# Finer pieces for the last step: the final two units on the second input are loaded, transposed and multiplied in ten pieces across the SP, Vector and Tensor engines

A Trainium2 kernel in raw Bass, reviewed for correctness before it was run.

## The reference

~~~python
import numpy as np
import jax
import jax.numpy as jnp
def _softmax(x, axis=-1):
    return jax.nn.softmax(x, axis=axis)
def _gelu(x):
    return jax.nn.gelu(x, approximate=True)
def _silu(x):
    return jax.nn.silu(x)
def _sigmoid(x):
    return jax.nn.sigmoid(x)
def _layernorm(x, axis=-1, eps=1e-05):
    m = jnp.mean(x, axis=axis, keepdims=True)
    v = jnp.var(x, axis=axis, keepdims=True)
    return (x - m) / jnp.sqrt(v + eps)
def _scatter_add(tgt, idx, src, axis=0):
    return tgt.at[idx].add(src)
def _segment_sum(src, seg, n):
    return jax.ops.segment_sum(src, seg, n)
kernel_name = 'mk_rec_standalone_d1_rec_r8_c40a51'
def setup_inputs(seed: int=0):
    np.random.seed(seed)
    _w = jnp.asarray
    def _rec_inputs():
        import jax
        import jax.numpy as jnp
        _rk = jax.random.key(seed)
        r_wfts = jax.random.uniform(jax.random.fold_in(_rk, 1), (1024, 5120), jnp.float32, 0.0, 1)
        r_bfts = jax.random.uniform(jax.random.fold_in(_rk, 2), (1024, 5120), jnp.float32, 0.0, 1)
        r_stm = jax.random.uniform(jax.random.fold_in(_rk, 3), (1024, 1), jnp.float32, 0.0, 0.999707)
        return (r_wfts, r_bfts, r_stm)
    r_wfts, r_bfts, r_stm = _rec_inputs()
    def _L0_rec_setup():
        import jax, jax.numpy as jnp
        import numpy as np
        NUM_FEATURES = 5120
        key = jax.random.key(seed)
        ks = jax.random.split(key, 9)
        B = 512
        wfts = jax.random.uniform(ks[0], (B, NUM_FEATURES), dtype=jnp.float32)
        bfts = jax.random.uniform(ks[1], (B, NUM_FEATURES), dtype=jnp.float32)
        stm = jax.random.uniform(ks[2], (B, 1), dtype=jnp.float32)
        s_ft = 1.0 / np.sqrt(NUM_FEATURES)
        ft_w = jax.random.uniform(ks[3], (4, NUM_FEATURES), jnp.float32, -s_ft, s_ft)
        ft_b = jax.random.uniform(ks[4], (4,), jnp.float32, -s_ft, s_ft)
        s1 = 1.0 / np.sqrt(8.0)
        l1_w = jax.random.uniform(ks[5], (8, 8), jnp.float32, -s1, s1)
        l1_b = jax.random.uniform(ks[6], (8,), jnp.float32, -s1, s1)
        l2_w = jax.random.uniform(ks[7], (1, 8), jnp.float32, -s1, s1)
        l2_b = jax.random.uniform(ks[8], (1,), jnp.float32, -s1, s1)
        return {'wfts': wfts, 'bfts': bfts, 'stm': stm, 'ft_w': ft_w, 'ft_b': ft_b, 'l1_w': l1_w, 'l1_b': l1_b, 'l2_w': l2_w, 'l2_b': l2_b}
    _L0_rec_all = _L0_rec_setup()
    _L0_rec_in = {k: v for k, v in _L0_rec_all.items() if k in ('ft_w', 'ft_b', 'l1_w', 'l1_b', 'l2_w', 'l2_b')}
    del _L0_rec_all
    return {'r_wfts': r_wfts, 'r_bfts': r_bfts, 'r_stm': r_stm, 'L0_rec_ft_w': _L0_rec_in['ft_w'], 'L0_rec_ft_b': _L0_rec_in['ft_b'], 'L0_rec_l1_w': _L0_rec_in['l1_w'], 'L0_rec_l1_b': _L0_rec_in['l1_b'], 'L0_rec_l2_w': _L0_rec_in['l2_w'], 'L0_rec_l2_b': _L0_rec_in['l2_b']}
def reference(r_wfts, r_bfts, r_stm, L0_rec_ft_w, L0_rec_ft_b, L0_rec_l1_w, L0_rec_l1_b, L0_rec_l2_w, L0_rec_l2_b):
    import jax
    import jax.numpy as jnp
    def _L0_rec_ref(wfts, bfts, stm, ft_w, ft_b, l1_w, l1_b, l2_w, l2_b):
        import jax, jax.numpy as jnp
        import numpy as np
        NUM_FEATURES = 5120
        w = jnp.einsum('bf,of->bo', wfts, ft_w) + ft_b
        b = jnp.einsum('bf,of->bo', bfts, ft_w) + ft_b
        acc = stm * jnp.concatenate([w, b], axis=1) + (1.0 - stm) * jnp.concatenate([b, w], axis=1)
        l1_x = jnp.clip(acc, 0.0, 1.0)
        l2_x = jnp.clip(jnp.einsum('bi,oi->bo', l1_x, l1_w) + l1_b, 0.0, 1.0)
        return jnp.einsum('bi,oi->bo', l2_x, l2_w) + l2_b
    y = _L0_rec_ref(r_wfts, r_bfts, r_stm, L0_rec_ft_w, L0_rec_ft_b, L0_rec_l1_w, L0_rec_l1_b, L0_rec_l2_w, L0_rec_l2_b)
    return y
_drawn_inputs = setup_inputs
def setup_inputs(seed=0):
    import zlib
    import numpy as np
    out = dict(_drawn_inputs(seed))
    spreads = {}
    factors = {'r_stm': 3.029, 'L0_rec_ft_b': 59.301}
    for name, (base, spread) in spreads.items():
        noise = np.random.default_rng([zlib.crc32(name.encode()), seed]).standard_normal(out[name].shape)
        drawn = base * np.exp(spread * noise) if base else spread * noise
        out[name] = jnp.asarray(drawn.astype(out[name].dtype))
    for name, factor in factors.items():
        out[name] = (out[name] * factor).astype(out[name].dtype)
    return out
~~~

## The kernel before

This version passed the check below.

~~~python
from contextlib import ExitStack
import numpy as np
import concourse.bass as bass
from concourse import mybir
from concourse.alu_op_type import AluOpType as ALU
F32 = mybir.dt.float32
P = 128
Q = 32
NQ = P // Q
ROWS, FEATURES = 1024, 5120
TILES = ROWS // P
OUT1 = 4
HID = 2 * OUT1
N = TILES * Q
CHUNKS = 8
UNIT_F = FEATURES // CHUNKS
BLOCKS = UNIT_F // Q
SIDES = 2
HALF_T = TILES // 2
STEP_CHUNKS = 2
STEP_UNITS = STEP_CHUNKS * SIDES
STEPS = CHUNKS // STEP_CHUNKS
UNITS = CHUNKS * SIDES
T_SLOTS = 2
TAIL = [(0, 8, 0, TILES), (8, 4, 0, TILES), (12, 4, 0, TILES), (16, 4, 0, HALF_T), (16, 4, HALF_T, HALF_T)]
GROUPS = NQ
GN = N // GROUPS
PAIRS = GROUPS * NQ
C_SEL, C_MASK, C_OFF, C_REST, C_L2W, C_L2B, C_END = np.cumsum([0, Q, PAIRS, 1, 1, 1, 1]).tolist()
R_SIGN, R_EYE, R_L1W, R_STM, R_FTB, R_L1B, R_END = np.cumsum([0, P, HID, P, N, Q, P]).tolist()
def lay_out_parameters(stm, ft_b, l1_w, l1_b, l2_w, l2_b):
    p = np.arange(P)
    second = p % HID >= OUT1
    cols = np.zeros((P, C_END), np.float32)
    cols[p, C_SEL + p % Q] = 1
    cols[p, C_MASK + p // HID] = 1
    cols[:, C_OFF] = second
    cols[:, C_REST] = ~second
    cols[:, C_L2W] = np.tile(l2_w[0], PAIRS)
    cols[:, C_L2B] = l2_b[0]
    rows = np.zeros((HID, R_END), np.float32)
    rows[p % Q // HID, R_SIGN + p] = np.where(second, -1, 1)
    rows[np.arange(HID), R_EYE + np.arange(HID)] = 1
    rows[:, R_L1W:R_L1W + P] = np.tile(l1_w, (1, PAIRS))
    rows[:NQ, R_STM:R_STM + N] = stm.reshape(TILES, NQ, Q).transpose(1, 0, 2).reshape(NQ, N)
    rows[0, R_FTB:R_FTB + Q] = np.tile(ft_b, Q // OUT1)
    rows[0, R_L1B:R_L1B + P] = np.tile(l1_b, PAIRS)
    return cols, rows
def evaluate(nc, wfts, bfts, ft_w, param_cols, param_rows, out):
    feats = [x.rearrange("(t p) f -> p t f", p=P) for x in (wfts, bfts)]
    with ExitStack() as ctx:
        def sb(name, shape):
            return ctx.enter_context(nc.sbuf_tensor(name, shape, F32))
        def ps(name, shape):
            return ctx.enter_context(nc.psum_tensor(name, shape, F32))
        def sem(name):
            return ctx.enter_context(nc.semaphore(name))
        raw = [sb(f"raw{u}", [P, TILES, UNIT_F]) for u in range(STEP_UNITS)]
        turned = [sb(f"turned{t}", [P, BLOCKS, TILES, Q]) for t in range(T_SLOTS)]
        w_rows = sb("w_rows", [Q, BLOCKS, Q])
        w_cols = sb("w_cols", [Q, BLOCKS, CHUNKS, OUT1])
        w_diag = [sb(f"w_diag{s}", [P, BLOCKS, NQ, 2, OUT1]) for s in range(STEP_CHUNKS)]
        cols = sb("cols", [P, C_END])
        rows = sb("rows", [HID, R_END])
        zero_row = sb("zero_row", [1, Q])
        one_row = sb("one_row", [1, N])
        mix = [sb(f"mix{s}", [P, N]) for s in range(SIDES)]
        l1_diag = sb("l1_diag", [P, PAIRS, HID])
        l2_diag = sb("l2_diag", [P, PAIRS])
        mixed = [sb(f"mixed{s}", [P, N]) for s in range(SIDES)]
        x1 = sb("x1", [P, GN])
        x2 = sb("x2", [P, GN])
        y_out = sb("y_out", [PAIRS, GN])
        acc = [ps(f"acc{s}", [P, 512]) for s in range(SIDES)]
        p_stm = ps("p_stm", [P, 512])
        p_l1w = ps("p_l1w", [P, 512])
        p_x1 = ps("p_x1", [P, 512])
        p_x2 = ps("p_x2", [P, 512])
        p_y = ps("p_y", [P, 512])
        loaded = [sem(f"loaded{h}") for h in range(2 * STEP_UNITS)]
        tail_loaded = [sem(f"tail_loaded{i}") for i in range(len(TAIL))]
        w_in = sem("w_in")
        rows_in = sem("rows_in")
        cols_in = sem("cols_in")
        rows_set = sem("rows_set")
        diag_zeroed = sem("diag_zeroed")
        w_turned = sem("w_turned")
        w_ready = sem("w_ready")
        halves_turned = sem("halves_turned")
        t_free = sem("t_free")
        b_summed = sem("b_summed")
        stm_spread = sem("stm_spread")
        l1_turned = sem("l1_turned")
        mix_ready = sem("mix_ready")
        l1_ready = sem("l1_ready")
        l2_ready = sem("l2_ready")
        w_mixed = sem("w_mixed")
        b_mixed = sem("b_mixed")
        x1_sum = sem("x1_sum")
        x1_ready = sem("x1_ready")
        x2_sum = sem("x2_sum")
        x2_ready = sem("x2_ready")
        y_sum = sem("y_sum")
        y_ready = sem("y_ready")
        stored = sem("stored")
        block = ctx.enter_context(nc.Block())
        @block.sync
        def _(sp):
            def load(step, u, first, blocks, tile, tiles):
                side, chunk = u // STEP_CHUNKS, step * STEP_CHUNKS + u % STEP_CHUNKS
                return sp.dma_start(raw[u][:, tile:tile + tiles, first * Q:(first + blocks) * Q],
                                    feats[side][:, tile:tile + tiles, bass.ds(chunk * UNIT_F + first * Q, blocks * Q)])
            def load_half(step, h):
                load(step, h // 2, 0, BLOCKS, h % 2 * HALF_T, HALF_T).then_inc(loaded[h], 16)
            for h in range(2 * STEP_UNITS):
                load_half(0, h)
                if h == 0:
                    sp.dma_start(w_rows[:].rearrange("p b f -> p (b f)"),
                                 ft_w.rearrange("o (c f) -> c o f", c=CHUNKS)).then_inc(w_in, 16)
                    sp.dma_start(rows[:], param_rows).then_inc(rows_in, 16)
                    sp.dma_start(cols[:], param_cols).then_inc(cols_in, 16)
            with sp.Fori(1, STEPS - 1) as step:
                for h in range(2 * STEP_UNITS):
                    sp.wait_ge(halves_turned, step * (2 * STEP_UNITS) + (h + 1 - 2 * STEP_UNITS))
                    load_half(step, h)
            turned_before = 2 * STEP_UNITS * (STEPS - 2)
            for h in range(2 * (STEP_UNITS - 1)):
                sp.wait_ge(halves_turned, turned_before + h + 1)
                load_half(STEPS - 1, h)
            sp.wait_ge(halves_turned, turned_before + 2 * STEP_UNITS)
            for i, piece in enumerate(TAIL):
                load(STEPS - 1, STEP_UNITS - 1, *piece).then_inc(tail_loaded[i], 16)
            sp.wait_ge(y_ready, 1)
            sp.dma_start(out.rearrange("(a b r) o -> b a (r o)", a=TILES // GROUPS, r=Q),
                         y_out[:].rearrange("b (a r) -> b a r", r=Q)).then_inc(stored, 16)
            sp.wait_ge(stored, 16)
        @block.gpsimd
        def _(pool):
            nc.gpsimd.memset(zero_row[:], 0.0).then_inc(rows_set, 1)
            nc.gpsimd.memset(one_row[:], 1.0).then_inc(rows_set, 1)
            for s in range(STEP_CHUNKS):
                nc.gpsimd.memset(w_diag[s][:], 0.0).then_inc(diag_zeroed, 1)
        @block.scalar
        def _(act):
            def lay_out(chunk, s):
                for q in range(NQ):
                    for twice in range(2):
                        last = nc.scalar.copy(w_diag[s][q * Q:(q + 1) * Q, :, q, twice, :],
                                              w_cols[:, :, bass.ds(chunk, 1), :].rearrange("p b a o -> p b (a o)"))
                    last.then_inc(w_ready, 1)
            act.wait_ge(diag_zeroed, STEP_CHUNKS)
            act.wait_ge(w_turned, 1)
            for s in range(STEP_CHUNKS):
                lay_out(s, s)
            with act.Fori(1, STEPS) as step:
                for s in range(STEP_CHUNKS):
                    act.wait_ge(t_free, step * STEP_UNITS + (T_SLOTS + STEP_CHUNKS + s + 1 - STEP_UNITS))
                    lay_out(step * STEP_CHUNKS + s, s)
        @block.vector
        def _(dve):
            dve.wait_ge(w_in, 16)
            nc.vector.transpose(w_cols[:].rearrange("p b c o -> p (b c o)"),
                                w_rows[:].rearrange("p b f -> p (b f)")).then_inc(w_turned, 1)
            dve.wait_ge(cols_in, 16)
            dve.wait_ge(stm_spread, 1)
            nc.vector.tensor_scalar(mix[0][:], p_stm[:, 0:N], cols[:, C_OFF:C_OFF + 1], None,
                                    ALU.add).then_inc(mix_ready, 1)
            nc.vector.tensor_scalar(mix[1][:], p_stm[:, 0:N], -1.0, cols[:, C_REST:C_REST + 1],
                                    ALU.mult, ALU.add).then_inc(mix_ready, 1)
            mask = cols[:, C_MASK:C_MASK + PAIRS]
            dve.wait_ge(l1_turned, 1)
            nc.vector.tensor_tensor(l1_diag[:], mask.rearrange("p (g a) -> p g a", a=1).broadcast_to([P, PAIRS, HID]),
                                    p_l1w[:, 0:HID].rearrange("p (a h) -> p a h", a=1).broadcast_to([P, PAIRS, HID]),
                                    ALU.mult).then_inc(l1_ready, 1)
            nc.vector.tensor_scalar(l2_diag[:], mask, cols[:, C_L2W:C_L2W + 1], None, ALU.mult).then_inc(l2_ready, 1)
            def turn(u, first, blocks, tile, tiles):
                src = raw[u][:, tile:tile + tiles, first * Q:(first + blocks) * Q]
                dst = turned[u % T_SLOTS][:, first:first + blocks, tile:tile + tiles]
                return nc.vector.transpose(dst.rearrange("p b t r -> p t b r"),
                                           src.rearrange("p t (b f) -> p t b f", f=Q))
            def turn_unit(step, u):
                dve.wait_ge(t_free, step * STEP_UNITS + (u + 1))
                for half in range(2):
                    dve.wait_ge(loaded[2 * u + half], step * 16 + 16)
                    turn(u, 0, BLOCKS, half * HALF_T, HALF_T).then_inc(halves_turned, 1)
            with dve.Fori(0, STEPS - 1) as step:
                for u in range(STEP_UNITS):
                    turn_unit(step, u)
            for u in range(STEP_UNITS - 1):
                turn_unit(STEPS - 1, u)
            dve.wait_ge(t_free, T_SLOTS + UNITS - STEP_CHUNKS)
            dve.wait_ge(mix_ready, 2)
            nc.vector.tensor_tensor(mixed[0][:], acc[0][:, 0:N], mix[0][:], ALU.mult).then_inc(w_mixed, 1)
            dve.wait_ge(t_free, UNITS)
            for i, piece in enumerate(TAIL):
                dve.wait_ge(tail_loaded[i], 16)
                turn(STEP_UNITS - 1, *piece).then_inc(halves_turned, 1)
            dve.wait_ge(b_summed, 1)
            nc.vector.tensor_tensor(mixed[1][:], acc[1][:, 0:N], mix[1][:], ALU.mult).then_inc(b_mixed, 1)
            dve.wait_ge(x1_sum, 1)
            nc.vector.tensor_scalar(x1[:], p_x1[:, 0:GN], 0.0, 1.0, ALU.max, ALU.min).then_inc(x1_ready, 1)
            dve.wait_ge(x2_sum, 1)
            nc.vector.tensor_scalar(x2[:], p_x2[:, 0:GN], 0.0, 1.0, ALU.max, ALU.min).then_inc(x2_ready, 1)
            dve.wait_ge(y_sum, 1)
            nc.vector.tensor_scalar(y_out[:], p_y[0:PAIRS, 0:GN], cols[0:PAIRS, C_L2B:C_L2B + 1], None, ALU.add).then_inc(y_ready, 1)
        @block.tensor
        def _(pe):
            pe.wait_ge(rows_set, 2)
            pe.wait_ge(rows_in, 16)
            for side in range(SIDES):
                for j in range(NQ):
                    bias = nc.tensor.matmul(acc[side][j * Q:(j + 1) * Q, 0:N], rows[0:1, R_FTB:R_FTB + Q] if j == 0 else zero_row[:],
                                            one_row[:], start=True, stop=False)
                    if side == SIDES - 1 and j < T_SLOTS:
                        bias.then_inc(t_free, 1)
            nc.tensor.matmul(p_stm[:, 0:N], rows[0:NQ, R_SIGN:R_SIGN + P], rows[0:NQ, R_STM:R_STM + N],
                             start=True, stop=True).then_inc(stm_spread, 1)
            nc.tensor.matmul(p_l1w[:, 0:HID], rows[:, R_L1W:R_L1W + P], rows[:, R_EYE:R_EYE + HID],
                             start=True, stop=True).then_inc(l1_turned, 1)
            nc.tensor.matmul(p_x2[:, 0:GN], rows[0:1, R_L1B:R_L1B + P], one_row[:, 0:GN], start=True, stop=False)
            def multiply(u, first, blocks, tile, tiles, stop=False):
                side, s = u // STEP_CHUNKS, u % STEP_CHUNKS
                for b in range(first, first + blocks):
                    j = b % NQ
                    last = nc.tensor.matmul(
                        acc[side][j * Q:(j + 1) * Q, tile * Q:(tile + tiles) * Q],
                        w_diag[s][:, b].rearrange("p q a o -> p (q a o)"),
                        turned[u % T_SLOTS][:, b, tile:tile + tiles].rearrange("p t r -> p (t r)"),
                        start=False, stop=stop and b >= BLOCKS - NQ)
                return last
            def multiply_unit(step, u, stop=False):
                if u < STEP_CHUNKS:
                    pe.wait_ge(w_ready, step * (NQ * STEP_CHUNKS) + NQ * (u + 1))
                pe.wait_ge(halves_turned, step * (2 * STEP_UNITS) + 2 * (u + 1))
                multiply(u, 0, BLOCKS, 0, TILES, stop).then_inc(t_free, 1)
            with pe.Fori(0, STEPS - 1) as step:
                for u in range(STEP_UNITS):
                    multiply_unit(step, u)
            for u in range(STEP_UNITS - 1):
                multiply_unit(STEPS - 1, u, stop=u == STEP_CHUNKS - 1)
            def add_groups(side):
                for g in range(GROUPS):
                    last = nc.tensor.matmul(p_x1[g * Q:(g + 1) * Q, 0:GN], cols[:, C_SEL:C_SEL + Q],
                                            mixed[side][:].rearrange("p (a g r) -> p g a r", g=GROUPS, r=Q)[:, g], start=side == 0, stop=side == 1)
                return last
            pe.wait_ge(w_mixed, 1)
            pe.wait_ge(cols_in, 16)
            add_groups(0)
            for i, piece in enumerate(TAIL):
                pe.wait_ge(halves_turned, 2 * (UNITS - 1) + i + 1)
                last = multiply(STEP_UNITS - 1, *piece, stop=i == len(TAIL) - 1)
            last.then_inc(b_summed, 1)
            pe.wait_ge(b_mixed, 1)
            add_groups(1).then_inc(x1_sum, 1)
            pe.wait_ge(l1_ready, 1)
            pe.wait_ge(x1_ready, 1)
            nc.tensor.matmul(p_x2[:, 0:GN], l1_diag[:].rearrange("p g h -> p (g h)"), x1[:],
                             start=False, stop=True).then_inc(x2_sum, 1)
            pe.wait_ge(l2_ready, 1)
            pe.wait_ge(x2_ready, 1)
            nc.tensor.matmul(p_y[0:PAIRS, 0:GN], l2_diag[:], x2[:], start=True, stop=True).then_inc(y_sum, 1)
def kernel(r_wfts, r_bfts, r_stm, L0_rec_ft_w, L0_rec_ft_b, L0_rec_l1_w, L0_rec_l1_b, L0_rec_l2_w, L0_rec_l2_b):
    import concourse.bacc as bacc
    from concourse.bass_utils import run_bass_kernel_spmd
    nc = bacc.Bacc("TRN2", target_bir_lowering=False, num_devices=1)
    small = [np.asarray(x) for x in (r_stm, L0_rec_ft_b, L0_rec_l1_w, L0_rec_l1_b, L0_rec_l2_w, L0_rec_l2_b)]
    cols, rows = lay_out_parameters(*small)
    arrays = {"wfts": np.asarray(r_wfts), "bfts": np.asarray(r_bfts), "ft_w": np.asarray(L0_rec_ft_w),
              "param_cols": cols, "param_rows": rows}
    args = [nc.dram_tensor(name, a.shape, mybir.dt.from_np(a.dtype), kind="ExternalInput").ap()
            for name, a in arrays.items()]
    out = nc.dram_tensor("out", (ROWS, 1), F32, kind="ExternalOutput").ap()
    evaluate(nc, *args, out)
    return run_bass_kernel_spmd(nc, [arrays], core_ids=[0]).results[0]["out"]
~~~

## The change

The last loads decide when the kernel can finish, so the change cuts the work after the final bytes arrive. Instead of splitting only the last unit into five pieces, `TAIL` now names a unit per piece and covers the last two units (3 pieces, then 7), ending in pieces of two row tiles. The first-side product `mixed[0]` moves to just before piece 1, and its group sums to just before piece 3, so both fill time in which the engines would wait for data. Loads, transposes and multiplies all walk the same list with their own semaphore thresholds.

~~~diff
--- before.py
+++ after.py
@@ -21,9 +21,11 @@
 STEP_UNITS = STEP_CHUNKS * SIDES
 STEPS = CHUNKS // STEP_CHUNKS
 UNITS = CHUNKS * SIDES
 T_SLOTS = 2
-TAIL = [(0, 8, 0, TILES), (8, 4, 0, TILES), (12, 4, 0, TILES), (16, 4, 0, HALF_T), (16, 4, HALF_T, HALF_T)]
+TAIL = ([(2, first, blocks, 0, TILES) for first, blocks in ((0, 10), (10, 5), (15, 5))]
+        + [(3, first, 4, 0, TILES) for first in (0, 4, 8, 12)]
+        + [(3, 16, 4, tile, tiles) for tile, tiles in ((0, 4), (4, 2), (6, 2))])
 GROUPS = NQ
 GN = N // GROUPS
 PAIRS = GROUPS * NQ
 C_SEL, C_MASK, C_OFF, C_REST, C_L2W, C_L2B, C_END = np.cumsum([0, Q, PAIRS, 1, 1, 1, 1]).tolist()
@@ -123,14 +125,14 @@
                 for h in range(2 * STEP_UNITS):
                     sp.wait_ge(halves_turned, step * (2 * STEP_UNITS) + (h + 1 - 2 * STEP_UNITS))
                     load_half(step, h)
             turned_before = 2 * STEP_UNITS * (STEPS - 2)
-            for h in range(2 * (STEP_UNITS - 1)):
+            for h in range(2 * STEP_CHUNKS):
                 sp.wait_ge(halves_turned, turned_before + h + 1)
                 load_half(STEPS - 1, h)
-            sp.wait_ge(halves_turned, turned_before + 2 * STEP_UNITS)
             for i, piece in enumerate(TAIL):
-                load(STEPS - 1, STEP_UNITS - 1, *piece).then_inc(tail_loaded[i], 16)
+                sp.wait_ge(halves_turned, turned_before + 2 * (piece[0] + 1))
+                load(STEPS - 1, *piece).then_inc(tail_loaded[i], 16)
             sp.wait_ge(y_ready, 1)
             sp.dma_start(out.rearrange("(a b r) o -> b a (r o)", a=TILES // GROUPS, r=Q),
                          y_out[:].rearrange("b (a r) -> b a r", r=Q)).then_inc(stored, 16)
             sp.wait_ge(stored, 16)
@@ -185,17 +187,18 @@
                     turn(u, 0, BLOCKS, half * HALF_T, HALF_T).then_inc(halves_turned, 1)
             with dve.Fori(0, STEPS - 1) as step:
                 for u in range(STEP_UNITS):
                     turn_unit(step, u)
-            for u in range(STEP_UNITS - 1):
+            for u in range(STEP_CHUNKS):
                 turn_unit(STEPS - 1, u)
-            dve.wait_ge(t_free, T_SLOTS + UNITS - STEP_CHUNKS)
-            dve.wait_ge(mix_ready, 2)
-            nc.vector.tensor_tensor(mixed[0][:], acc[0][:, 0:N], mix[0][:], ALU.mult).then_inc(w_mixed, 1)
-            dve.wait_ge(t_free, UNITS)
-            for i, piece in enumerate(TAIL):
+            for i, (u, *part) in enumerate(TAIL):
+                dve.wait_ge(t_free, STEP_UNITS * (STEPS - 1) + u + 1)
+                if i == 1:
+                    dve.wait_ge(t_free, T_SLOTS + UNITS - STEP_CHUNKS)
+                    dve.wait_ge(mix_ready, 2)
+                    nc.vector.tensor_tensor(mixed[0][:], acc[0][:, 0:N], mix[0][:], ALU.mult).then_inc(w_mixed, 1)
                 dve.wait_ge(tail_loaded[i], 16)
-                turn(STEP_UNITS - 1, *piece).then_inc(halves_turned, 1)
+                turn(u, *part).then_inc(halves_turned, 1)
             dve.wait_ge(b_summed, 1)
             nc.vector.tensor_tensor(mixed[1][:], acc[1][:, 0:N], mix[1][:], ALU.mult).then_inc(b_mixed, 1)
             dve.wait_ge(x1_sum, 1)
             nc.vector.tensor_scalar(x1[:], p_x1[:, 0:GN], 0.0, 1.0, ALU.max, ALU.min).then_inc(x1_ready, 1)
@@ -235,21 +238,22 @@
                 multiply(u, 0, BLOCKS, 0, TILES, stop).then_inc(t_free, 1)
             with pe.Fori(0, STEPS - 1) as step:
                 for u in range(STEP_UNITS):
                     multiply_unit(step, u)
-            for u in range(STEP_UNITS - 1):
+            for u in range(STEP_CHUNKS):
                 multiply_unit(STEPS - 1, u, stop=u == STEP_CHUNKS - 1)
             def add_groups(side):
                 for g in range(GROUPS):
                     last = nc.tensor.matmul(p_x1[g * Q:(g + 1) * Q, 0:GN], cols[:, C_SEL:C_SEL + Q],
                                             mixed[side][:].rearrange("p (a g r) -> p g a r", g=GROUPS, r=Q)[:, g], start=side == 0, stop=side == 1)
                 return last
-            pe.wait_ge(w_mixed, 1)
-            pe.wait_ge(cols_in, 16)
-            add_groups(0)
             for i, piece in enumerate(TAIL):
-                pe.wait_ge(halves_turned, 2 * (UNITS - 1) + i + 1)
-                last = multiply(STEP_UNITS - 1, *piece, stop=i == len(TAIL) - 1)
+                if i == 3:
+                    pe.wait_ge(w_mixed, 1)
+                    pe.wait_ge(cols_in, 16)
+                    add_groups(0)
+                pe.wait_ge(halves_turned, 2 * (UNITS - STEP_CHUNKS) + i + 1)
+                last = multiply(*piece, stop=i == len(TAIL) - 1)
             last.then_inc(b_summed, 1)
             pe.wait_ge(b_mixed, 1)
             add_groups(1).then_inc(x1_sum, 1)
             pe.wait_ge(l1_ready, 1)
~~~

## The check

The check is the build for the chip, then a run in the instruction-level simulator with its race detector on. The run must end, and the outputs must be finite and agree with the reference within bounds. The ways it can end:

A. it passes
B. a data race: two accesses to the same memory (SBUF, PSUM or DRAM) that nothing orders, a PSUM bank conflict among them
C. a semaphore race: a wait that different increments can meet, or an increment or clear that is not ordered with a wait and can change what the wait sees
D. deadlock or hang: instructions wait on each other for ever, whether the build finds the cycle, the simulator stops, or the run times out
E. NaN or inf turns up in an output or on the way
F. wrong values: finite, but they differ from the reference by more than the check allows
G. a read of memory that was never written or still holds another tile's data, or an access out of bounds
H. the build refuses the kernel: no space, an operand or instruction that the hardware rules do not allow, or a check of the builder such as low-precision accumulation
I. the chip stops the program with an error

## The review, before the run

The constants are TILES=8, BLOCKS=20, STEPS=4, STEP_UNITS=4, UNITS=16 and T_SLOTS=2. Units 0 to 11 run in loops, 12 and 13 as full units, and 14 and 15 as `TAIL` pieces 0 to 9.

**Coverage.** Unit u=2 has blocks 0-9, 10-14 and 15-19 over all tiles. Unit u=3 has blocks 0-15 in fours over all tiles, then blocks 16-19 over tiles 0-3, 4-5 and 6-7. Every block and tile appears once. The tuple order (u, first, blocks, tile, tiles) matches `load(STEPS - 1, *piece)`, `turn(u, *part)` and `multiply(*piece, ...)`. In `load`, u=2 and u=3 give side 1 and chunks 6 and 7.

**`turned` slots against `t_free`.** PE adds 2 at the bias matmuls and 1 for each of units 0 to 13, so the final value is 16; the pieces add none.
- `STEP_UNITS * (STEPS - 1) + u + 1` is 15 for u=2, which means unit 12 has been multiplied and slot 0 is free.
- For u=3 it is 16, which means unit 13 is done and slot 1 is free.
- No wait exceeds 16, so none is unreachable.

**`acc[0]` read.** At `i == 1`, `T_SLOTS + UNITS - STEP_CHUNKS` is 16. Unit 13 is the last side-0 unit, so the sum is complete. PE then writes only `acc[1]`, `p_x1`, `p_x2` and `p_y`, which are other banks, because each [P, 512] fp32 tensor fills one 2 KiB bank.

**`halves_turned`.** Units 0 to 13 give 28 increments, and the pieces bring 29 to 38. PE waits for `2 * (UNITS - STEP_CHUNKS) + i + 1`, which is 29 to 38. All increments come from DVE in program order, so each threshold identifies one piece.

**`raw` reuse.** `turned_before` is 16. SP waits for 17 to 20 before reloading units 0 and 1. Its piece waits `turned_before + 2 * (piece[0] + 1)` are 22 and 24, exactly the ends of step 2's units 2 and 3. Reloads therefore follow the last reads.

**Load semaphores.** `tail_loaded` is sized by `len(TAIL)`, giving ten semaphores, each raised once to 16. `loaded[0..3]` reach 64 and `loaded[4..7]` reach 48, which are the largest values waited for. About 42 semaphores are used.

**Overlap inside a buffer.** DMA fills a later piece of `raw[u]` while DVE reads an earlier one, and DVE writes later blocks or tiles of `turned` while PE reads earlier ones. The rectangles are disjoint. The old list already had column and tile splits.

**Deadlock.** DVE at piece 1 needs unit 13's multiply, which needs only `halves_turned` 28. PE at `i == 3` needs `w_mixed`, which DVE raises before piece 1's transpose. PE's pieces 0 to 2 do not depend on `add_groups(0)`. There is no cycle.

**`w_diag`.** ACT's last layouts wait for `t_free` 13 and 14, when units 10 and 11 are finished. PE waits for `w_ready` at units 12 and 13, and units 14 and 15 reuse those weights. Nothing overwrites them.

**PSUM accumulation.** The bias matmuls start each quadrant over columns 0:256, and all pieces use `start=False`. `add_groups(0)` starts `p_x1` in another bank, so it clears no bits of `acc[1]`; the PSUM page of the Trainium skill limits that clearing to the bank and quadrants written.

The last piece sets `stop` only on columns 192:256, where the old one did so on 128:256. The same page says that flag has no observable hardware effect, and the partial-column pattern already passed. `b_summed` sits on PE's last matmul before DVE reads `acc[1]`.

**Shapes.** Five-block and two-tile transposes stay 32 wide with four-dimensional patterns as before. A 64-column matmul is ordinary. Accumulation order within each quadrant is still by block, so the numerics are unchanged.

**Least trust:** the `turned[1]` pieces for blocks 16-19, where strided DVE writes interleave with PE reads, together with the narrower `stop` range. Both extend a form that already passed.

Chances: A 94%, B 2%, C 1%, D 1%, E 0.3%, F 0.7%, G 0.4%, H 0.5%, I 0.1%.
Forecast: A.

## The result

The version passed the check.

## An earlier try

An earlier version of this change failed with a data race:

~~~text
PsumBankConflict: PSUM bank conflict (core 0): PE WRITE(acc1) and the earlier DVE READ(acc1) both use PSUM bank 1, partitions 0-31, and nothing orders them: the earlier instruction is DVE instruction #45 and engine PE is only synchronized with DVE instructions through #44. Two engines may not access one 2048-byte PSUM bank within the same 32-partition quadrant at the same time, reads included and whether or not their bytes overlap (here partitions 0-127 on DVE and 0-31 on PE): the bank is one single-ported RAM per partition and the hardware does not arbitrate. On trn2 the NEFF runs to completion and NRT reports TRAINIUM_NC_ERROR_TYPE_PSUM_COLLISION (NRT_EXEC_COMPLETED_WITH_ERR, code 1004), a colliding read can return corrupted data and a colliding Activation or DVE write is mostly dropped; measured for every pairing of a PE write, an Activation read or write and a DVE read or write in one block, clean across quadrants and across banks. Order the two with a semaphore wait, or put them on different banks. (neuron-cc's scheduler fences such pairs, in a pass concourse does not run; Tile serializes the accesses to each PSUM bank.)
[cut]
~~~

From that version to this one:

~~~diff
--- before.py
+++ after.py
@@ -25,7 +25,6 @@
 TAIL = ([(2, first, blocks, 0, TILES) for first, blocks in ((0, 10), (10, 5), (15, 5))]
         + [(3, first, 4, 0, TILES) for first in (0, 4, 8, 12)]
         + [(3, 16, 4, tile, tiles) for tile, tiles in ((0, 4), (4, 2), (6, 2))])
-LATE = TAIL[-1][3] * Q
 GROUPS = NQ
 GN = N // GROUPS
 PAIRS = GROUPS * NQ
@@ -199,10 +198,8 @@
                     nc.vector.tensor_tensor(mixed[0][:], acc[0][:, 0:N], mix[0][:], ALU.mult).then_inc(w_mixed, 1)
                 dve.wait_ge(tail_loaded[i], 16)
                 turn(u, *part).then_inc(halves_turned, 1)
-            for lot, (start, end) in enumerate(((0, LATE), (LATE, N))):
-                dve.wait_ge(b_summed, lot + 1)
-                nc.vector.tensor_tensor(mixed[1][:, start:end], acc[1][:, start:end], mix[1][:, start:end],
-                                        ALU.mult).then_inc(b_mixed, 1)
+            dve.wait_ge(b_summed, 1)
+            nc.vector.tensor_tensor(mixed[1][:], acc[1][:, 0:N], mix[1][:], ALU.mult).then_inc(b_mixed, 1)
             dve.wait_ge(x1_sum, 1)
             nc.vector.tensor_scalar(x1[:], p_x1[:, 0:GN], 0.0, 1.0, ALU.max, ALU.min).then_inc(x1_ready, 1)
             dve.wait_ge(x2_sum, 1)
@@ -256,9 +253,8 @@
                     add_groups(0)
                 pe.wait_ge(halves_turned, 2 * (UNITS - STEP_CHUNKS) + i + 1)
                 last = multiply(*piece, stop=i == len(TAIL) - 1)
-                if i >= len(TAIL) - 2:
-                    last.then_inc(b_summed, 1)
-            pe.wait_ge(b_mixed, 2)
+            last.then_inc(b_summed, 1)
+            pe.wait_ge(b_mixed, 1)
             add_groups(1).then_inc(x1_sum, 1)
             pe.wait_ge(l1_ready, 1)
             pe.wait_ge(x1_ready, 1)
~~~

## Why

The new version passed. An earlier try failed, and the printed diff from it to this version touches only the second-side product and its `b_summed` and `b_mixed` counts. That failure therefore shows one place where this change can go wrong.

**`acc[1]` in PSUM bank 1.** The earlier try raised `b_summed` after each of the last two pieces and let DVE multiply columns 0:`LATE` after the first raise. `LATE` is `TAIL[-1][3] * Q`, which is 6 × 32 = 192. PE's last piece writes columns 192:256.

The columns are disjoint, but both lie in bank 1. The message says a conflict counts "whether or not their bytes overlap". The Trainium skill's PSUM page likewise says to guard by bank and quadrant, not by address.

The message's numbers fit a count of DVE's compute instructions, numbered from one and with waits left out:
- five for setup (`w_cols`, two `mix`, `l1_diag`, `l2_diag`);
- 24 transposes in the loop and four for units 12 and 13, making 33;
- piece 0 is 34, `mixed[0]` is 35, and pieces 1 to 9 are 36 to 44.

The first partial product is then number 45. PE's last piece waits for `halves_turned` 38, which the piece 9 transpose raises. That puts PE in step with DVE through number 44 only. DVE's read at 45 needed only the raise after piece 8, so nothing ordered it against piece 9's matmuls.

In this version, as in the kernel before, `last.then_inc(b_summed, 1)` follows the piece loop, so the only raise sits on PE's final write to `acc[1]`. DVE's single read follows `dve.wait_ge(b_summed, 1)`, and PE writes that bank no more.

**`acc[0]` beside running pieces.** DVE reads `acc[0]` after `dve.wait_ge(t_free, T_SLOTS + UNITS - STEP_CHUNKS)`. That is 16, reached when unit 13, the last first-side unit, is multiplied. PE then writes `acc[1]` and `p_x1`, which are other banks. Reading after only piece 0's threshold of 15 would leave unit 13 writing the bank (not run).

**`turned` slots.** `dve.wait_ge(t_free, STEP_UNITS * (STEPS - 1) + u + 1)` gives 15 for u=2 and 16 for u=3. The first frees slot 0 after unit 12, the second slot 1 after unit 13. A threshold one lower for u=2 would let DVE overwrite blocks that unit 12 still reads (not run). For u=3 the wait for 16 at `i == 1` already covers the slot.

**`raw` reuse.** `sp.wait_ge(halves_turned, turned_before + 2 * (piece[0] + 1))` gives 22 and 24, the ends of units 10 and 11. Those were the last transposes out of `raw[2]` and `raw[3]`. Dropping the `+ 1` gives 20 for u=2 and allows the overwrite before unit 10 is turned (not run).

**Piece counting.** Units 0 to 13 raise `halves_turned` to 28 and the ten pieces raise it to 38. PE waits for `2 * (UNITS - STEP_CHUNKS) + i + 1`, which is 29 to 38. Keeping the old base `2 * (UNITS - 1)` would ask for 39 at piece 8, which nothing reaches, and hang PE there (not run).

**Moved work.** PE's wait for `w_mixed` stands before piece 3, and DVE raises `w_mixed` before piece 1's transpose. DVE's wait there needs unit 13 multiplied, which stands earlier in PE's code than the pieces. There is no cycle.

The runs do not show whether the new version is faster. They also do not test the other slips named here, nor any split of the second-side product that keeps its halves in separate banks.

## On a chip

No chip run is shown. The pass leaves open whether the finer pieces shorten the kernel and whether a chip gives the same result. For the bank rule itself, the PSUM page of the Trainium skill reports that a collision raises an error and can corrupt reads on trn2. That this version has none rests on the code and the race detector.

## The review in hindsight

The forecast was right. The step that decides it, given the earlier try, is "`b_summed` sits on PE's last matmul before DVE reads `acc[1]`", together with the check that `acc[0]` is read while PE works in other banks.

Two small flaws remain. The review put least trust in the `turned[1]` pieces and the `stop` range, where disjoint regions and an already passing form made the case easy. The bank shared by the last pieces and the DVE product was the tighter place, and it got one short sentence.

It also wrote that unit 13's multiply "needs only `halves_turned` 28". `multiply_unit` also waits for `w_ready` when `u < STEP_CHUNKS`, here 3 × 8 + 8 = 32. ACT supplies that after `t_free` 14, so the no-cycle result stands, and the `w_diag` paragraph holds the pieces of that argument.

## What to carry to other kernels

When a final accumulation is cut into pieces, an early read of finished columns still conflicts with later matmuls into the same PSUM bank and quadrant that nothing orders against it. Check which write raises the reader's semaphore, and whether any later write to that bank and quadrant is unordered with the read. Parts in different banks do not share a bank, but each read still needs a wait for its own part's last write. When one list drives loads, transposes and multiplies, recompute each engine's base count and final count, and check that every wait is for a value that is actually reached and that stands for the event the waiting instruction needs.
